# A change to a kernel

A Trainium2 kernel in raw Bass. Each change is traced through the code before it is run; then its result is given, and at the end why.

## The inputs

From the reference program:

~~~python
kernel_name = 'mk_xattn_ffn_d1_seqx_r4_0aba3b'
~~~

The reference program's inputs, by name, type and shape:

~~~text
x: float32 [32, 128, 256]
ctx_1024: float32 [32, 128, 256]
L0_xattn_Wq: float32 [256, 256]
L0_xattn_bq: float32 [256]
L0_xattn_Wk: float32 [256, 256]
L0_xattn_bk: float32 [256]
L0_xattn_Wv: float32 [256, 256]
L0_xattn_bv: float32 [256]
L0_xattn_Wd: float32 [256, 256]
L0_xattn_bd: float32 [256]
L0_ffn_w_red: float32 [256, 16]
L0_ffn_wg: float32 [8, 16]
L0_ffn_W1: float32 [8, 256, 512]
L0_ffn_b1: float32 [8, 512]
L0_ffn_W2: float32 [8, 512, 256]
L0_ffn_b2: float32 [8, 256]
~~~

## The kernel

This version passes the check below. Parts that the changes do not touch are left out, as marked.

~~~python
import concourse.bass as bass
from concourse import mybir
from contextlib import ExitStack
P = 128
C = 256
NH = 16
HD = C // NH
NT = 32
NTOK = NT * P
NE = 8
HID = 512
NG = 16
KC = C // P
KH = HID // P
NS = NT + NE - 1
NSP = NS + 1
EXT = C + NE
SC = EXT
RS = EXT + 1
NB_ = EXT + 2
ROW = EXT + 3
EPS = 1e-5
W1W = KC * HID + KH
# ... lines 24 to 30 stand in the diff
LAGSB = 4
NH2 = NT // 2
R1 = 20
# ... lines 34 to 44 left out
NEXT = LAST + 1 - FIRST
HALVES_IN = 0
DOUBLE = (0, 1)
# ... lines 48 to 59 stand in the diff
    first = t - HALVES_IN + sum(HALVES_IN <= d < t for d in DOUBLE)
    return range(first, first + 1 + (t in DOUBLE)) if HALVES_IN <= t < B2_IN else ()
def live(t):
# ... lines 63 to 69 stand in the diff
    row_scr = nc.dram_tensor("row_scr", [NTOK, ROW], f32, kind="Internal").ap()
    es = ExitStack()
    with es:
        def sb(name, shape, dt=f32):
            return es.enter_context(nc.sbuf_tensor(name, shape, dt))
        S = {n: es.enter_context(nc.semaphore(n)) for n in SEMS}
        w1b = sb("w1b", [P, NE, W1W])
        b2b = sb("b2b", [P, NE * C])
        w1f = w1b[:, :, :].rearrange("p e n -> p (e n)")
        w2 = sb("w2", [P, NE * KH * C])
        wA = sb("wA", [P, KC * (3 * C + NE)])
        wT = wA[:, :].rearrange("p (a n) -> p a n", a=KC)
        wD = sb("wD", [P, KC, EXT])
        gate = wT[:, :, 3 * C:3 * C + NE]
        bqkv = sb("bqkv", [P, 3, C])
        bdb = sb("bdb", [P, EXT])
        bdc = sb("bdc", [P, KC])
        ones = sb("ones", [P, P], bf16)
        ident = sb("ident", [P, P])
        mask = sb("mask", [P, NB])
# ... lines 90 to 99 left out
        pid = sb("pid", [P, 1])
        seg = sb("seg", [P, NE, NT])
        seg_a = sb("seg_a", [P, NE, R1])
# ... lines 103 to 111 stand in the diff
        kx = sb("kx", [P, 2, NH * P])
        ax = sb("ax", [P, NH * P])
        a2 = [sb(f"a2{k}", [P, C]) for k in range(2)]
        mx = sb("mx", [P, NH])
        sm = sb("sm", [P, NH])
        rsm = sb("rsm", [P, NH])
        oT = sb("oT", [P, KC, P])
        cat = [sb(f"cat{k}", [P, ROW]) for k in range(CR)]
        junk = sb("junk", [P, C])
# ... lines 121 to 127 stand in the diff
        glog = sb("glog", [P, NT, NE])
        gsc = sb("gsc", [P, CR, NE])
# ... lines 130 to 154 stand in the diff
        texp = sb("texp", [P, NSP], i32)
        ohe = oh[:, :, :].rearrange("p n e -> p e n")
        ohe_a = oh[:, 0:R1, :].rearrange("p n e -> p e n")
# ... lines 158 to 174 left out
        selr = [x0[:, 1152 * k:1152 * (k + 1)].bitcast(bf16).rearrange("p (r n) -> p r n", n=SELR)[:, :, 0:NH2]
                for k in range(2)]
        selk = [x0[:, 2304 + 720 * k:3024 + 720 * k].bitcast(bf16)[:, 0:3 * S2P * NH2]
# ... lines 178 to 185 left out
        ig = [sb(f"ig{k}", [P, 1], i32) for k in range(RB)]
        isc = [sb(f"isc{k}", [P, 1], i32) for k in range(YR)]
        gr = [r0[:, k * ROW:(k + 1) * ROW] for k in range(RB)]
        yo = [r0[:, RB * ROW + k * C:RB * ROW + (k + 1) * C] for k in range(YR)]
        w1s = [r1[:, k * W1W:(k + 1) * W1W] for k in range(2)]
        hT = [wA[:, k * HID:(k + 1) * HID].rearrange("p (k c) -> p k c", k=KH) for k in range(2)]
        gT = [wA[:, 2 * HID + k * C:2 * HID + (k + 1) * C].rearrange("p (a c) -> p a c", a=KC) for k in range(2)]
        xg = [r0[:, RB * ROW + (YR + 1 + k) * C:RB * ROW + (YR + 2 + k) * C] for k in range(2)]
        yb = [r0[:, RB * ROW + YR * C:RB * ROW + (YR + 1) * C], r1[:, 2 * W1W:2 * W1W + C]]
        held = sb("held", [P, 2])
        rsc = [sb(f"rsc{k}", [P, 1])[:, :] for k in range(2)]
        bH = [bKV, bL]
        def spread_heads(in_):
            return in_.unsqueeze(2).broadcast_to((P, NH, NB, HD))
        def block(t):
# ... lines 201 to 224 stand in the diff
                if live(a):
                    eng.wait_ge(S["qad"], a + 1)
                    eng.dma_start(qkv_scr[a], qkv[a % 2][:, :, :]).then_inc(S[f"st_q{a % 2}"], 16)
                if live(g):
                    eng.wait_ge(S["nb"], g + 1)
                    eng.wait_ge(S["rsd"], g + 1)
                    eng.wait_ge(S["score"], g + 1)
                    eng.dma_start(row_scr[g * P:(g + 1) * P, :], cat[g % CR][:, :]).then_inc(S[f"st_r{g % CR}"], 16)
                n = t + 5
# ... lines 234 to 245 stand in the diff
                    eng.wait_ge(S[f"st_q{a % 2}"], (a // 2 + 1) * 16)
                    if a > 1:
                        eng.wait_ge(S["kx"], a - 1)
                        eng.wait_ge(S["pad"], a - 1)
                    eng.dma_start(ql[a % 2][:, :, :], qkv_scr[a].rearrange("(b l) x c -> x b l c", b=NB)
# ... lines 251 to 254 left out
                if 0 <= m < B2_PARTS:
                    if m == 0:
                        eng.wait_ge(S["gxs"], 1)
                    h = NE * C // B2_PARTS
                    eng.dma_start(b2b[:, m * h:(m + 1) * h], b2.rearrange("e c -> (e c)").rearrange("(o n) -> o n", o=1)
# ... lines 260 to 276 stand in the diff
        def pool_constants(eng):
            eng.memset(pad[:, :, :], 0.0).then_inc(S["zeroed"], 1)
            eng.memset(ones[:, :], 1.0)
            eng.memset(tri[:, :], 0.0)
            eng.memset(seg_a[:, :, :], 1.0)
            eng.memset(seg[:, :, :], 1.0).then_inc(S["filled"], 1)
            eng.wait_ge(S["filled"], 3)
            eng.affine_select(out=tri[:, :], in_=tri[:, :], compare_op=ALU.is_gt, fill=-1.0, base=0,
# ... lines 285 to 293 left out
            eng.iota(pid[:, :], [[0, 1]], base=0, channel_multiplier=1,
                     allow_small_or_imprecise_dtypes=True).then_inc(S["const"], 1)
        def pool_norm(eng):
            eng.wait_ge(S["filled"], 2)
            eng.wait_ge(S["nmax"], 1)
            eng.tensor_tensor(nri[:, :], nrm[:, :], half8[:, :], ALU.pow).then_inc(S["gpow"], 1)
        def pool_attention(eng):
            for t in range(-1, LAST + 1):
# ... lines 302 to 318 stand in the diff
                    eng.tensor_copy(cat[d % CR][:, RS:RS + 1], rs[t % 3][:, 1:2]).then_inc(S["rsd"], 1)
                if t == -1:
                    pool_norm(eng)
                if t == 0:
                    pool_constants(eng)
                if live(z):
                    eng.wait_ge(S["mask"], 1)
                    eng.wait_ge(S[f"ld_q{z % 2}"], (z // 2 + 1) * 16)
# ... lines 327 to 333 stand in the diff
                        eng.wait_ge(S[done], count)
                    eng.tensor_tensor(block(kx[:, z % 2, :]), spread_heads(ql[z % 2][:, :, 0:HD]), mask_b,
                                      ALU.mult).then_inc(S["kx"], 1)
                if live(v):
                    if v == 0:
                        eng.wait_ge(S["ld_bd"], 16)
                        eng.wait_ge(S["gxs"], 1)
                    eng.wait_ge(S["qad"], v + 1)
                    eng.tensor_tensor(xt[:, v % XR, :], xt[:, v % XR, :], bdb[:, :], ALU.add).then_inc(S["xb"], 1)
# ... lines 343 to 352 left out
                eng.tensor_copy(isc[k][:, :], (idg if c < S1 else ids)[:, c:c + 1]).then_inc(S["isc"], 1)
# ... lines 354 to 359 left out
        def pool_gather(eng, a):
# ... lines 361 to 364 left out
            if a == S1:
                eng.wait_ge(S["idg"], 1)
                eng.wait_ge(S["ids"], 1)
                for k in range(CR):
                    eng.wait_ge(S[f"st_r{k}"], len(range(k, NT, CR)) * 16)
            if slotted(a):
# ... lines 371 to 373 left out
                eng.tensor_copy(ig[k][:, :], idg[:, a:a + 1]).then_inc(S["ig"], 1)
                eng.wait_ge(S["ig"], a + 1)
                if a >= RB:
                    eng.wait_ge(S["yo"], a + 1 - RB)
                eng.tensor_tensor(held[:, 0:1], half[:, :], half[:, :], ALU.add)
                eng.indirect_dma_start(gr[k], None, row_scr[0:R1 * P] if a < S1 else row_scr,
                                       bass.IndirectOffsetOnAxis(ap=ig[k][:, :], axis=0)
                                       ).then_inc(S[f"gat{k}"], 16)
# ... lines 382 to 419 stand in the diff
                              nri[:, :].unsqueeze(1).broadcast_to((P, KC, NE)), ALU.mult).then_inc(S["gate"], 1)
            eng.wait_ge(S["ident"], 1)
            eng.tensor_reduce(mask[:, :], ident[:, :].rearrange("p (x b) -> p b x", b=NB), AX,
                              ALU.add).then_inc(S["mask"], 1)
        def expand(eng, s1):
# ... lines 425 to 432 stand in the diff
                eng.wait_ge(S["ld_b"], 48)
            if a > 1:
                eng.wait_ge(S[f"st_q{a % 2}"], a // 2 * 16)
            for k in range(2):
                i_ = eng.tensor_tensor(qkv[a % 2][:, :, 2 * k * HD:(2 * k + 1) * HD], heads(bKV[:, k * C:(k + 1) * C], k),
                                       heads(bqkv[:, k, :], k), ALU.add)
            i_.then_inc(S["kvad"], 1)
        def vector_q(eng, a):
            eng.wait_ge(S["qq"], a + 1)
            eng.wait_ge(S["rs"], a + 1)
            eng.scalar_tensor_tensor(qkv[a % 2][:, :, HD:2 * HD], heads(bQ[:, 0:C], 0), rs[(a - 1) % 3][:, 0:1],
                                     heads(bqkv[:, 2, :], 0), ALU.mult, ALU.add)
            if a >= XR:
                eng.wait_ge(S["x2"], a - XR + 1)
            eng.tensor_copy(xt[:, a % XR, C:EXT], bQ[:, C:EXT]).then_inc(S["qad"], 1)
        def vector_attention(eng):
            for t in range(LAST + 1):
                a, s0, s1, w = t, t - 3, t - 4, t - 5
                if live(s1) and not live(a):
                    expand(eng, s1)
# ... lines 453 to 455 left out
                if a == 0:
                    eng.wait_ge(S["ld_bc"], 16)
                    eng.tensor_copy(bdm, bdc[:, :].unsqueeze(2).broadcast_to((P, KC, P))).then_inc(S["bdm"], 1)
                if a == 1:
# ... lines 460 to 470 stand in the diff
                    eng.wait_ge(S["mx"], s0 + 1)
                    eng.tensor_tensor(lg, lg, mx[:, :].unsqueeze(2).broadcast_to((P, NH, NH)),
                                      ALU.subtract).then_inc(S["lsub"], 1)
                if live(w):
                    eng.wait_ge(S["wd"], w + 1)
                    eng.wait_ge(S["xb"], w + 1)
                    if w >= CR:
                        eng.wait_ge(S[f"st_r{w % CR}"], w // CR * 16)
                    eng.tensor_tensor(cat[w % CR][:, 0:EXT], bY[:, 0:EXT], xt[:, w % XR, :],
                                      ALU.add).then_inc(S["x2"], 1)
                    eng.wait_ge(S["x2"], w + 1)
                    if w > 0:
                        eng.wait_ge(S["gsub"], w)
                    eng.tensor_reduce(gm[:, :], cat[w % CR][:, C:EXT], AX, ALU.max,
                                      negate=True).then_inc(S["gm"], 1)
# ... lines 486 to 495 left out
                    eng.tensor_reduce(sm[:, :], pr.rearrange("p (g j) -> p g j", g=NH), AX, ALU.add).then_inc(S["sm"], 1)
# ... lines 497 to 629 left out
                eng.tensor_scalar(texp[:, S1:NS], tsum, float(NE - 1), None, ALU.min).then_inc(S["texp"], 1)
# ... lines 631 to 636 left out
                eng.tensor_tensor(ids[:, S1:NS], emp, inv, ALU.add).then_inc(S["ids"], 1)
# ... lines 638 to 654 left out
        def vector_down(eng, s):
            b = s - 3
            if b == 0:
                eng.wait_ge(S["ld_b2"], 16 * B2_PARTS)
            if slotted(b):
                k = b % YR
                eb = eng.value_load(texp[0:1, b:b + 1], min_val=0, max_val=NE - 1)
                eng.reciprocal(rsc[b % 2], gr[b % RB][:, SC:SC + 1]).then_inc(S["rsc"], 1)
                eng.wait_ge(S["down"], b + 1)
                eng.tensor_tensor(yb[b % 2], bQ[:, 0:C], b2b[:, bass.ds(eb * C, C)], ALU.add).then_inc(S["yb"], 1)
                eng.wait_ge(S["yb"], b + 1)
# ... lines 666 to 668 left out
                eng.scalar_tensor_tensor(yo[k], yb[b % 2], rsc[b % 2], gr[b % RB][:, 0:C],
                                         ALU.mult, ALU.add).then_inc(S["yo"], 1)
        def moments(eng, k, w, in_):
            if k + (0, 7)[w] > 0:
                eng.wait_ge(S["rs"], k + (0, 7)[w])
            if w == 1 and k > 0:
                eng.wait_ge(S["nb"], k)
            eng.activation(junk[:, :], in_, ACT.Identity, scale=-1.0 / C,
                           accum_out=nm[:, w:w + 1]).then_inc(S[f"nm{w}"], 1)
# ... lines 678 to 727 stand in the diff
                    eng.wait_ge(S["rs"], t + 2)
                    r = rs[t % 3][:, 1:2]
                    eng.wait_ge(S["nm1"], d + 1)
                    eng.activation(cat[d % CR][:, NB_:NB_ + 1], nm[:, 1:2], ACT.Copy, scale=r).then_inc(S["nb"], 1)
                    eng.wait_ge(S["gsub"], d + 1)
                    if d < HOLD:
                        eng.activation(ge[:, :], glog[:, d, :], ACT.Exp, scale=r,
                                       accum_out=cat[d % CR][:, SC:SC + 1]).then_inc(S["score"], 1)
                    else:
                        eng.activation(gsc[:, d - HOLD, :], glog[:, d, :], ACT.Copy,
                                       scale=r).then_inc(S["scaled"], 1)
                if 0 <= t < 5:
                    scalar_ahead(eng, t)
                if live(z):
                    eng.wait_ge(S["zeroed"], 1)
                    eng.wait_ge(S[f"ld_q{z % 2}"], (z // 2 + 1) * 16)
                    if z > 2:
                        eng.wait_ge(S["pvo"], z - 2)
                    eng.activation(pad[:, z % 3, :].rearrange("p (w l i) -> p w l i", w=2, l=NH)[:, :, :, 0:HD],
                                   ql[z % 2][:, :, HD:].rearrange("p l (w i) -> p w l i", w=2),
                                   ACT.Copy).then_inc(S["pad"], 1)
                if live(s0):
                    eng.wait_ge(S["lsub"], s0 + 1)
                    if s0 > 0:
                        eng.wait_ge(S["norm"], s0)
                    eng.activation(pr, bL[:, 0:C], ACT.Exp, scale=HD ** -0.5).then_inc(S["exp"], 1)
                if t == NT + 2:
                    for s in SLOTS_AT[NT + 1]:
                        scalar_ffn(eng, s)
                if live(w):
                    eng.wait_ge(S["gm"], w + 1)
# ... lines 759 to 764 stand in the diff
                    eng.wait_ge(S["pvo"], s1 + 1)
                    if s1 > 0:
                        eng.wait_ge(S["wd"], s1)
                    eng.activation(oT[:, :, :].rearrange("p m (i b) -> p m i b", i=NH),
                                   bO[:, 0:C].rearrange("p (m b i) -> p m i b", m=KC, i=NH),
                                   ACT.Copy).then_inc(S["oT"], 1)
# ... lines 771 to 773 left out
                        scalar_ffn(eng, s)
            eng.wait_ge(S["scaled"], CR)
            for d in range(HOLD, NT):
# ... lines 777 to 782 stand in the diff
                k = n % RB
                eng.wait_ge(S[f"gat{k}"], (n // RB + 1) * 16)
                if n > 1:
                    eng.wait_ge(S["gtr"], n - 1)
                eng.activation(xg[n % 2], gr[k][:, 0:C], ACT.Identity, bias=gr[k][:, NB_:NB_ + 1],
                               scale=gr[k][:, RS:RS + 1]).then_inc(S["xg"], 1)
        def scalar_ffn(eng, s):
            a = s - 2
            if slotted(a):
# ... lines 792 to 794 left out
                for k in range(KH):
                    i_ = eng.activation(hT[a % 2][:, k, :], bH[a % 2][:, k * P:(k + 1) * P], ACT.Gelu,
                                        bias=w1s[a % 2][:, KC * HID + k:KC * HID + k + 1])
                i_.then_inc(S["gel"], 1)
# ... lines 799 to 853 stand in the diff
                for s in range(2):
                    for r in range(4):
                        l = 8 * m + 2 * r + s
                        i_ = eng.matmul(out_[32 * r:32 * (r + 1), m * P:(m + 1) * P],
                                        stat[:, 32 * l - 16 * s:32 * l - 16 * s + 32],
                                        moving[:, l * P:(l + 1) * P], start=(s == 0), stop=(s == 1))
            return i_
        def tensor_attention(eng):
            for t in range(LAST + 1):
                a, s0, s1, w = t, t - 3, t - 4, t - 5
                if t < 5:
                    tensor_project(eng, a)
                if live(s1) and not live(a):
                    tensor_turn(eng, t, s1)
                if live(s0):
                    eng.wait_ge(S["kx"], s0 + 1)
                    eng.wait_ge(S["pad"], s0 + 1)
                    if s0 > 0:
                        eng.wait_ge(S["exp"], s0)
                    blocks(eng, bL, pad[:, s0 % 3, 0:2 * C], kx[:, s0 % 2, :]).then_inc(S["qk"], 1)
                if t == ROUTE + 2:
                    eng.wait_ge(S["cnt_r"], 1)
                if live(w):
                    if w > 0:
# ... lines 878 to 884 stand in the diff
                    i_.then_inc(S["wd"], 1)
                if live(s1) and live(a):
                    tensor_turn(eng, t, s1)
                if live(a) and t >= 5:
# ... lines 889 to 894 stand in the diff
                if t == ROUTE + 7:
                    tensor_inverse_a(eng)
                if live(s1):
                    if s1 > 0:
                        eng.wait_ge(S["oT"], s1)
                    blocks(eng, bO, pad[:, s1 % 3, 2 * C:4 * C], ax[:, :]).then_inc(S["pvo"], 1)
# ... lines 901 to 906 left out
                if t < 4:
                    fill(eng, 10, bA)
                if t == NT + 5:
                    tensor_counts(eng)
        def tensor_project(eng, a):
            tensor_kv(eng, a)
# ... lines 913 to 934 stand in the diff
                i_ = eng.transpose(bA[:, k * P:(k + 1) * P], a2[s1 % 2][:, k * P:(k + 1) * P], ident[:, :])
# ... lines 936 to 950 stand in the diff
            eng.matmul(bA[:, C:C + NE * R1], tri[:, :], ohe_a, start=True, stop=True)
            eng.matmul(bY[:, EXT:EXT + NE * R1], ones[:, :], ohe_a, start=True, stop=True).then_inc(S["cnt_a"], 1)
        def tensor_inverse_a(eng):
            for n in range(R1):
# ... lines 955 to 957 left out
                i_ = eng.matmul(bA[:, C:C + 2 * S1], selr_a[k][:, :, n % NH1],
                                selk_a[k][:, 1:3, :, n % NH1].rearrange("p w k -> p (w k)"),
                                start=(n == 0), stop=(n == R1 - 1))
            i_.then_inc(S["invmm_a"], 1)
        def tensor_counts(eng):
# ... lines 963 to 968 stand in the diff
            eng.wait_ge(S["oT"], NT)
            for n in range(NT):
                k = n // NH2
                if n % NH2 == 0:
                    eng.wait_ge(S["selk"], k + 1)
                i_ = eng.matmul(bO[:, 0:3 * S2P], selr[k][:, :, n % NH2],
                                selk[k][:, :, :, n % NH2].rearrange("p w k -> p (w k)"),
                                start=(n == 0), stop=(n == NT - 1))
            i_.then_inc(S["invmm"], 1)
        def tensor_up(eng, s):
            a = s - 2
            if slotted(a):
                if a == 0:
                    eng.wait_ge(S["kvad"], NT)
                if a == 1:
                    eng.wait_ge(S["exp"], NT)
# ... lines 985 to 988 left out
                for k in range(KH):
                    for c in range(KC):
                        i_ = eng.matmul(bH[a % 2][:, k * P:(k + 1) * P],
                                        w1s[a % 2][:, c * HID + k * P:c * HID + (k + 1) * P],
                                        gT[a % 2][:, c, :], start=(c == 0), stop=(c == KC - 1))
                i_.then_inc(S["up"], 1)
        def tensor_rows(eng, s):
            n = s - 1
            if slotted(n):
# ... lines 998 to 1005 stand in the diff
        def tensor_down(eng, s):
            b = s - 3
            if b == 0:
                eng.wait_ge(S["texp_a"], 1)
                eng.wait_ge(S["ld_moe"], MOE)
            if b == S1:
                eng.wait_ge(S["texp"], 1)
            if slotted(b):
                eb = eng.value_load(texp[0:1, b:b + 1], min_val=0, max_val=NE - 1)
                if b > 0:
                    eng.wait_ge(S["yb"], b)
                else:
                    eng.wait_ge(S["qad"], NT)
                eng.wait_ge(S["gel"], b + 1)
                for k in range(KH):
                    i_ = eng.matmul(bQ[:, 0:C], hT[b % 2][:, k, :],
# ... lines 1022 to 1024 left out
        rv_a, rv = [0], [0]
# ... lines 1026 to 1053 left out
        def _(eng):
            tensor_setup(eng)
            tensor_attention(eng)
            for s in range(NEXT, NS + LAGSB):
                tensor_up(eng, s)
                tensor_rows(eng, s)
# ... lines 1060 to 1076 stand in the diff
    build(nc, *args, out)
    r = run_bass_kernel_spmd(nc, [arrays], core_ids=[0])
    return r.results[0]["out"].reshape(NT, P, C)
~~~

## The check

Each version is built for the chip and then run in the instruction-level simulator with its race detector on. The run must end, and the outputs must be finite and agree with the reference within bounds. A version can fail by a data race, a semaphore race, a deadlock, NaN or inf, wrong values, a read of memory that it has not written, or a refusal by the build. The simulator fills memory that was never written with NaN and refuses most reads of bytes that still belong to an earlier tile.

## Change 1, to the kernel above

~~~diff
--- before.py
+++ after.py
@@ -24,7 +24,7 @@
 NB = P // NH
 W3 = 3 * HD
 XR = 12
-CT = 6
+XC = 4
 CR = 5
 RB = 6
 YR = 4
@@ -48,12 +48,13 @@
 MOE = 16 * 4 * NE
 B2_IN = HALVES_IN + 4 * NE - len(DOUBLE)
 B2_PARTS = 4
+SHARE = 3
 SELR = NH2 + 2
 PIECES = (("oh_a", 1), ("rv_a", 5), ("rv_a", 10), ("rv_a", 13), ("texp_a", 1), ("selk_a", 1), ("taken_a", 1))
-SEMS = ("ld_xx ld_cc ld_x0 ld_x1 ld_x2 ld_c0 ld_c1 ld_c2 st_q0 st_q1 ld_q0 ld_q1 st_r0 st_r1 st_r2 st_r3 st_r4 ld_w0 ld_w1 ld_w2 ld_w3 ld_g ld_b ld_bd "
-        "ld_b1 ld_bc ld_moe ld_b2 pad0 filled ident iotas const zeroed mask nmax gpow wrt ctr0 ctr bdm gmm gate gx gxs "
-        "wtr wTk wTv wTq wTd wqs wqc gsq nr2 wgd wide tr_in xT qq kv kvad qad xb kx pad qk mx lsub exp sm rsm norm tr_a ax pvo oT wd x2 nb gm gsub "
-        "scaled score nm0 nm1 va0 va1 ve0 ve1 pw rs rsd oh cnt rv selr selp selk invmm texp idg ids ig isc yo yb "
+SEMS = ("ld_xx ld_cc ld_x0 ld_x1 ld_x2 ld_c0 ld_c1 st_q0 st_q1 ld_q0 ld_q1 st_r0 st_r1 st_r2 st_r3 st_r4 ld_wq ld_wkv ld_wd ld_wo ld_g ld_b ld_bd "
+        "ld_bc ld_moe ld_b2 filled ident iotas const zeroed mask nmax gpow ctr0 ctr bdm gmm gate gx gxs "
+        "wqs wTq gsq nr2 wide qq kv kvad qad xb kx pad qk mx lsub exp sm rsm norm tr_a ax axs pvo oT wd x2 nb gm gsub "
+        "scaled score nm0 nm1 va0 va1 ve rs rsd oh cnt rv selr selp selk invmm texp idg ids ig isc yo yb "
         "oh_a cnt_a cnt_r rv_a selr_a selp_a selk_a invmm_a texp_a idg_a taken_a "
         "gat0 gat1 gat2 gat3 gat4 gat5 xg sca0 sca1 sca2 sca3 w1s gT rsc up gtr gel down").split()
 def halves_at(t):
@@ -63,7 +64,7 @@
     return 0 <= t < NT
 def slotted(s):
     return 0 <= s < NS
-def build(nc, x, ctx_in, Wq, bq, Wk, bk, Wv, bv, Wd, bd, w_red, wg, W1, b1, W2, b2, out):
+def build(nc, x, xc, wkvT, wqT, wdT, Wd, bq, bk, bv, bd, bd_col, w_redT, wgT_in, wg, W1b, W2, b2, out):
     f32, bf16, i32 = mybir.dt.float32, mybir.dt.bfloat16, mybir.dt.int32
     ALU, ACT, AX = mybir.AluOpType, mybir.ActivationFunctionType, mybir.AxisListType.X
     qkv_scr = nc.dram_tensor("qkv_scr", [NT, P, NH, W3], f32, kind="Internal").ap()
@@ -103,9 +104,7 @@
         one8 = sb("one8", [P, NE])
         taken = sb("taken", [P, NE])
         xt = sb("xt", [P, XR, EXT])
-        ct = sb("ct", [P, CT, C])
         qsum = sb("qsum", [P, KC])
-        xcT = sb("xcT", [P, 4, P])
         qkv = [sb(f"qkv{k}", [P, NH, W3]) for k in range(2)]
         ql = [sb(f"ql{k}", [P, NH, W3]) for k in range(2)]
         pad = sb("pad", [P, 3, 4 * C])
@@ -121,7 +120,6 @@
         nm, va = (sb(n, [P, 2]) for n in ("nm", "va"))
         ve = sb("ve", [P, 2])
         rs = [sb(f"rs{k}", [P, 2]) for k in range(3)]
-        eps2 = sb("eps2", [P, 2])
         half2 = sb("half2", [P, 2])
         gm = sb("gm", [P, 1])
         ge = sb("ge", [P, NE])
@@ -130,25 +128,24 @@
         def bank(name):
             return es.enter_context(nc.psum_tensor(name, [P, 512], f32))
         bT, bQ, bKV, bO, bY, bA, bL, bX = (bank(n) for n in ("bT", "bQ", "bKV", "bO", "bY", "bA", "bL", "bX"))
-        wbank = (bO, bL, bA, bX)
         lg = bL[:, 0:C].rearrange("p (g j) -> p g j", g=NH)
         pr = bX[:, 0:C]
         def fl(t):
             return t[:, :, :].rearrange("p a b -> p (a b)")
         x0, x1 = fl(kx), fl(pad)
-        wst = [x0[:, 2048 + 512 * w:2560 + 512 * w].rearrange("p (a c) -> p a c", a=KC) for w in range(4)]
-        wrp, wrT = (b2b[:, k * C:(k + 1) * C].rearrange("p (a c) -> p a c", a=KC) for k in range(2))
+        wst = x0[:, 2048:2560].rearrange("p (a c) -> p a c", a=KC)
+        wrT = b2b[0:NG, 0:C]
+        mean = b2b[:, C:C + P]
         wrc = b2b[:, 4 * C:5 * C].rearrange("p (a c) -> p a c", a=KC)
         bdm = b2b[:, 5 * C:6 * C].rearrange("p (a c) -> p a c", a=KC)
         wgT = sb("wgT", [NG, NE])
         wsum = sb("wsum", [NG, 1])
-        wgd = b2b[0:NG, 3 * C:3 * C + P]
         wgb, wgs = (b2b[:, 2 * C + k * P:2 * C + (k + 1) * P] for k in range(2))
         nr2, nrm, nri = (sb(n, [P, NE]) for n in ("nr2", "nrm", "nri"))
         warm = sb("warm", [P, 2])
-        b1s = sb("b1s", [NE * KH, P])
         r0 = sb("r0", [P, 3800])[:, :]
         r1 = sb("r1", [P, 2 * W1W + C])[:, :]
+        xcT = r1[:, 0:XC * 4 * P].rearrange("p (n a c) -> p n a c", n=XC, a=4)
         oh = sb("oh", [P, NT, NE], bf16)
         idg = sb("idg", [P, NSP], i32)
         ids = sb("ids", [P, NSP], i32)
@@ -201,24 +198,23 @@
             return t.rearrange("p (l b i) -> p l b i", l=NH, b=NB)
         mask_b = mask[:, :].unsqueeze(1).unsqueeze(3).broadcast_to((P, NH, NB, HD))
         def sync_setup(eng):
-            for w, src in ((1, Wk), (2, Wv), (0, Wq)):
-                eng.dma_start(wst[w], src.rearrange("(a p) c -> p a c", p=P)).then_inc(S[f"ld_w{w}"], 16)
+            eng.dma_start(wT[:, :, 0:2 * C], wkvT).then_inc(S["ld_wkv"], 16)
+            eng.dma_start(wT[:, :, 2 * C:3 * C], wqT).then_inc(S["ld_wq"], 16)
             for k, src in enumerate((bk, bv, bq)):
                 eng.dma_start(bqkv[:, k, :], src.rearrange("(o n) -> o n", o=1).broadcast_to((P, C))
                               ).then_inc(S["ld_b"], 16)
         def sync_setup_output(eng):
-            eng.dma_start(wst[3], Wd.rearrange("(a p) c -> p a c", p=P)).then_inc(S["ld_w3"], 16)
+            eng.dma_start(wst, Wd.rearrange("(a p) c -> p a c", p=P)).then_inc(S["ld_wo"], 16)
+            eng.dma_start(wD[:, :, 0:C], wdT).then_inc(S["ld_wd"], 16)
             eng.dma_start(bdb[:, 0:C], bd.rearrange("(o n) -> o n", o=1).broadcast_to((P, C))).then_inc(S["ld_bd"], 16)
-            eng.dma_start(b1s[:, :], b1.rearrange("e (k p) -> (e k) p", p=P)).then_inc(S["ld_b1"], 16)
         def expert(eng, m, lo, hi):
             n = m % NE
             if m < NE:
-                eng.dma_start(w1b[:, n, lo * HID:hi * HID].rearrange("p (k h) -> p k h", h=HID),
-                              W1[n].rearrange("(k p) h -> p k h", p=P)[:, lo:hi, :]).then_inc(S["ld_moe"], 16)
+                lo, hi = lo * HID, hi * HID + (KH if hi == KC else 0)
+                eng.dma_start(w1b[:, n, lo:hi], W1b[n][:, lo:hi]).then_inc(S["ld_moe"], 16)
             else:
-                lo, hi = 2 * lo, 2 * hi
-                eng.dma_start(w2[:, (n * KH + lo) * C:(n * KH + hi) * C].rearrange("p (k c) -> p k c", c=C),
-                              W2[n].rearrange("(k p) c -> p k c", p=P)[:, lo:hi, :]).then_inc(S["ld_moe"], 16)
+                lo, hi = 2 * lo * C, 2 * hi * C
+                eng.dma_start(w2[:, n * KH * C + lo:n * KH * C + hi], W2[n][:, lo:hi]).then_inc(S["ld_moe"], 16)
         def sync_attention(eng):
             for t in range(-3, LAST + 1):
                 a, g = t, t - 7
@@ -234,12 +230,12 @@
                 if live(n) and n % 2 == 0:
                     if n >= XR:
                         eng.wait_ge(S["x2"], n - XR + 2)
-                    if n >= CT:
-                        eng.wait_ge(S["tr_in"], n - CT + 2)
-                    eng.dma_start(xt[:, n % XR:n % XR + 2, 0:C], x[n:n + 2].rearrange("n p c -> p n c")
-                                  ).then_inc(S[f"ld_x{n // 2 % 3}"], 16)
-                    eng.dma_start(ct[:, n % CT:n % CT + 2, :], ctx_in[n:n + 2].rearrange("n p c -> p n c")
-                                  ).then_inc(S[f"ld_c{n // 2 % 3}"], 16)
+                    eng.dma_start(xt[:, n % XR:n % XR + 2, 0:C], x[n // 2]).then_inc(S[f"ld_x{n // 2 % 3}"], 16)
+                c = t + 3 if t > 0 else t + 5 if t == -3 else NT
+                if live(c) and c % 2 == 0:
+                    if c >= XC:
+                        eng.wait_ge(S["qq"], c - XC + 2)
+                    eng.dma_start(xcT[:, c % XC:c % XC + 2, :, :], xc[c // 2]).then_inc(S[f"ld_c{c // 2 % 2}"], 16)
                 if t == -3:
                     sync_setup_output(eng)
                 if live(a):
@@ -260,17 +256,16 @@
                                   [:, m * h:(m + 1) * h].broadcast_to((P, h))).then_inc(S["ld_b2"], 16)
         def pool_setup(eng):
             eng.memset(ident[:, :], 0.0).then_inc(S["filled"], 1)
+            eng.memset(mean, -1.0 / C)
             eng.memset(half[:, :], -0.5)
             eng.memset(half2[:, :], -0.5)
             eng.memset(half8[:, :], -0.5)
-            eng.memset(eps2[:, :], EPS)
             eng.memset(nm[:, :], 0.0)
             eng.memset(va[:, :], 0.0)
             eng.memset(ve[:, :], 1.0).then_inc(S["filled"], 1)
             eng.wait_ge(S["filled"], 1)
             eng.affine_select(out=ident[:, :], in_=ident[:, :], compare_op=ALU.not_equal, fill=1.0,
                               base=0, pattern=[[-1, P]], channel_multiplier=1).then_inc(S["ident"], 1)
-            eng.memset(wrp, 0.0).then_inc(S["pad0"], 1)
             eng.iota(io_r1[:, :], [[1, P]], base=0, channel_multiplier=0, allow_small_or_imprecise_dtypes=True)
             eng.iota(io_k1[:, :], [[P, NSP]], base=0, channel_multiplier=0,
                      allow_small_or_imprecise_dtypes=True).then_inc(S["iotas"], 1)
@@ -302,17 +297,19 @@
                 n, v, d, z = t + 1, t - 2, t - 6, t - 2
                 if live(n) or live(d):
                     if live(n):
-                        eng.wait_ge(S["ve0"], n + 1)
+                        eng.wait_ge(S["va0"], n + 1)
                         if n > 2:
                             eng.wait_ge(S["qad"], n - 2)
                     if live(d):
-                        eng.wait_ge(S["ve1"], d + 1)
+                        eng.wait_ge(S["va1"], d + 1)
                         if d > 2:
                             eng.wait_ge(S["nb"], d - 2)
                             if d - 3 < HOLD:
                                 eng.wait_ge(S["score"], d - 2)
                             else:
                                 eng.wait_ge(S["scaled"], d - 2 - HOLD)
+                    eng.tensor_scalar(ve[:, :], va[:, :], 1.0 / C, EPS, ALU.mult, ALU.add).then_inc(S["ve"], 1)
+                    eng.wait_ge(S["ve"], t + 2)
                     eng.tensor_tensor(rs[t % 3][:, :], ve[:, :], half2[:, :], ALU.pow).then_inc(S["rs"], 1)
                 if live(d):
                     eng.wait_ge(S["rs"], t + 2)
@@ -327,7 +324,6 @@
                     if z > 1:
                         eng.wait_ge(S["qk"], z - 1)
                     if z == 1:
-                        eng.wait_ge(S["wTd"], 1)
                         eng.wait_ge(S["gx"], 1)
                     if 0 <= t - ROUTE - 1 < len(PIECES):
                         done, count = PIECES[t - ROUTE - 1]
@@ -382,38 +378,25 @@
         def pool_end(eng):
             for k in range(YR):
                 eng.wait_ge(S[f"sca{k}"], len(range(k, NS, YR)) * 16)
-        def weight_place(w):
-            dst = wD[:, :, 0:C] if w == 3 else wT[:, :, (2, 0, 1)[w] * C:((2, 0, 1)[w] + 1) * C]
-            return dst, wbank[w][:, :].rearrange("p (a c) -> p a c", a=KC)
         def vector_setup(eng):
             eng.wait_ge(S["iotas"], 1)
             for wide, row, n in ((io_r, io_r1, P), (io_k, io_k1, NSP)):
                 eng.tensor_copy(wide[:, :, :], row[:, :].unsqueeze(2).broadcast_to((P, n, NT // 2))
                                 ).then_inc(S["wide"], 1)
-            eng.wait_ge(S["wtr"], 1)
-            eng.tensor_copy(*weight_place(1)).then_inc(S["wTk"], 1)
-            eng.wait_ge(S["ld_w0"], 16)
-            eng.tensor_reduce(qsum[:, :], wst[0], AX, ALU.add, negate=True).then_inc(S["wqs"], 1)
-            eng.wait_ge(S["wqs"], 1)
-            eng.scalar_tensor_tensor(wst[0], qsum[:, :].unsqueeze(2).broadcast_to((P, KC, C)), 1.0 / C, wst[0],
-                                     ALU.mult, ALU.add).then_inc(S["wqc"], 1)
-            eng.wait_ge(S["ld_g"], 32)
+            eng.wait_ge(S["ld_g"], 48)
             eng.tensor_tensor(wgs, wgb, wgb, ALU.mult).then_inc(S["gsq"], 1)
             eng.wait_ge(S["gsq"], 1)
             eng.tensor_reduce(nr2[:, :], wgs.rearrange("p (e g) -> p e g", e=NE), AX,
                               ALU.add).then_inc(S["nr2"], 1)
             eng.wait_ge(S["nr2"], 1)
             eng.tensor_scalar(nrm[:, :], nr2[:, :], 1e-8, None, ALU.max).then_inc(S["nmax"], 1)
-            eng.wait_ge(S["ident"], 1)
-            eng.tensor_tensor(wgd.rearrange("p (e g) -> p e g", e=NE), wgb[0:NG].rearrange("p (e g) -> p e g", e=NE),
-                              ident[0:NG, 0:NG].unsqueeze(1).broadcast_to((NG, NE, NG)), ALU.mult).then_inc(S["wgd"], 1)
-            eng.wait_ge(S["wgd"], 1)
-            eng.tensor_reduce(wgT[:, :], wgd.rearrange("p (e g) -> p e g", e=NE), AX, ALU.add)
-            eng.wait_ge(S["wrt"], 1)
-            eng.tensor_reduce(wsum[:, :], bY[0:NG, 0:C], AX, ALU.add, negate=True).then_inc(S["ctr0"], 1)
+            eng.tensor_reduce(wsum[:, :], wrT, AX, ALU.add, negate=True).then_inc(S["ctr0"], 1)
             eng.wait_ge(S["ctr0"], 1)
             eng.scalar_tensor_tensor(wrc[0:NG, :, :].rearrange("p a c -> p (a c)"), wsum[:, :].broadcast_to((NG, C)),
-                                     1.0 / C, bY[0:NG, 0:C], ALU.mult, ALU.add).then_inc(S["ctr"], 1)
+                                     1.0 / C, wrT, ALU.mult, ALU.add).then_inc(S["ctr"], 1)
+            eng.wait_ge(S["wqs"], 1)
+            eng.tensor_tensor(wT[:, :, 2 * C:3 * C], wT[:, :, 2 * C:3 * C],
+                              bX[:, 0:C].unsqueeze(1).broadcast_to((P, KC, C)), ALU.add).then_inc(S["wTq"], 1)
             eng.wait_ge(S["gpow"], 1)
             eng.wait_ge(S["gmm"], 1)
             eng.tensor_tensor(gate, bY[:, C:C + KC * NE].rearrange("p (a e) -> p a e", a=KC),
@@ -425,8 +408,11 @@
             eng.wait_ge(S["tr_a"], s1 + 1)
             if s1 > 0:
                 eng.wait_ge(S["pvo"], s1)
-            eng.tensor_tensor(block(ax[:, :]), spread_heads(bA[:, 0:C].rearrange("p (l i) -> p l i", l=NH)),
-                              mask_b, ALU.mult).then_inc(S["ax"], 1)
+            eng.tensor_tensor(block(ax[:, :])[:, :, SHARE:, :],
+                              bA[:, 0:C].rearrange("p (l i) -> p l i", l=NH).unsqueeze(2)
+                              .broadcast_to((P, NH, NB - SHARE, HD)),
+                              mask[:, SHARE:].unsqueeze(1).unsqueeze(3).broadcast_to((P, NH, NB - SHARE, HD)),
+                              ALU.mult).then_inc(S["ax"], 1)
         def vector_kv(eng, a):
             eng.wait_ge(S["kv"], a + 1)
             if a == 0:
@@ -460,11 +446,8 @@
                     eng.wait_ge(S["gx"], 1)
                     eng.wait_ge(S["ld_bd"], 16)
                     eng.tensor_copy(bdb[:, C:EXT], bY[:, 304:304 + NE])
-                    eng.tensor_copy(wD[:, :, C:EXT], bY[:, 320:320 + KC * NE].rearrange("p (a e) -> p a e", a=KC))
-                    eng.tensor_copy(w1b[:, :, KC * HID:], bY[:, 352:352 + NE * KH]
-                                    .rearrange("p (e k) -> p e k", e=NE)).then_inc(S["gxs"], 1)
-                    eng.wait_ge(S["wtr"], 4)
-                    eng.tensor_copy(*weight_place(3)).then_inc(S["wTd"], 1)
+                    eng.tensor_copy(wD[:, :, C:EXT], bY[:, 320:320 + KC * NE].rearrange("p (a e) -> p a e", a=KC)
+                                    ).then_inc(S["gxs"], 1)
                 if live(s0):
                     eng.wait_ge(S["qk"], s0 + 1)
                     eng.tensor_reduce(mx[:, :], lg, AX, ALU.max).then_inc(S["mx"], 1)
@@ -678,50 +661,30 @@
             eng.wait_ge(S[f"nm{w}"], k + 1)
             eng.activation(junk[:, :], in_, ACT.Square, bias=nm[:, w:w + 1],
                            accum_out=va[:, w:w + 1]).then_inc(S[f"va{w}"], 1)
-            eng.wait_ge(S[f"va{w}"], k + 1)
-            eng.activation(ve[:, w:w + 1], va[:, w:w + 1], ACT.Identity,
-                           bias=eps2[:, w:w + 1], scale=1.0 / C).then_inc(S[f"ve{w}"], 1)
-        def scalar_turned(eng, a):
-            eng.wait_ge(S["tr_in"], a + 1)
-            if a > 0:
-                eng.wait_ge(S["kv"], a)
-                eng.wait_ge(S["qq"], a)
-            eng.activation(xcT[:, :, :], bT[:, :].rearrange("p (a c) -> p a c", a=2 * KC),
-                           ACT.Copy).then_inc(S["xT"], 1)
         def scalar_ahead(eng, t):
             n = t + 2
-            if live(t + 1) and t < 4:
-                scalar_turned(eng, t + 1)
             if live(n):
                 eng.wait_ge(S[f"ld_x{n // 2 % 3}"], (n // 6 + 1) * 16)
                 moments(eng, n, 0, xt[:, n % XR, 0:C])
-            if live(t + 1) and t >= 4:
-                scalar_turned(eng, t + 1)
-        def scalar_weight(eng, k, w, done):
-            eng.wait_ge(S["wtr"], k)
-            eng.activation(*weight_place(w), ACT.Copy).then_inc(S[done], 1)
         def scalar_attention(eng):
-            eng.dma_start(ct[:, 0, :], ctx_in[0]).then_inc(S["ld_cc"], 16)
-            eng.dma_start(xt[:, 0, 0:C], x[0]).then_inc(S["ld_xx"], 16)
-            eng.wait_ge(S["pad0"], 1)
-            eng.dma_start(wrp[:, :, 0:NG], w_red.rearrange("(a p) g -> p a g", p=P)).then_inc(S["ld_g"], 16)
-            eng.dma_start(wgb, wg.rearrange("e g -> (e g)").rearrange("(o n) -> o n", o=1)
-                          .broadcast_to((P, NE * NG))).then_inc(S["ld_g"], 16)
             with nc.allow_non_contiguous_dma("bd by columns, 256 elements"):
-                eng.dma_start(ct[:, 1, :], ctx_in[1]).then_inc(S["ld_c0"], 16)
-                eng.dma_start(xt[:, 1, 0:C], x[1]).then_inc(S["ld_x0"], 16)
-                eng.dma_start(bdc[:, :], bd.rearrange("(a p) -> p a", p=P)).then_inc(S["ld_bc"], 16)
+                eng.dma_start(xcT[:, 0, :, :], xc[0][:, 0, :, :]).then_inc(S["ld_cc"], 16)
+                eng.dma_start(xt[:, 0, 0:C], x[0][:, 0, :]).then_inc(S["ld_xx"], 16)
+                eng.dma_start(wrT, w_redT).then_inc(S["ld_g"], 16)
+                eng.dma_start(wgT[:, :], wgT_in).then_inc(S["ld_g"], 16)
+                eng.dma_start(wgb, wg.rearrange("e g -> (e g)").rearrange("(o n) -> o n", o=1)
+                              .broadcast_to((P, NE * NG))).then_inc(S["ld_g"], 16)
+                eng.dma_start(xcT[:, 1, :, :], xc[0][:, 1, :, :]).then_inc(S["ld_c0"], 16)
+                eng.dma_start(xt[:, 1, 0:C], x[0][:, 1, :]).then_inc(S["ld_x0"], 16)
+                eng.dma_start(bdc[:, :], bd_col).then_inc(S["ld_bc"], 16)
             eng.wait_ge(S["filled"], 2)
             eng.activation(warm[:, 0:1], half[:, :], ACT.Exp)
             for t in range(-2, LAST + 1):
                 a, z, s0, s1, w, d = t, t - 2, t - 3, t - 4, t - 5, t - 6
                 if t == -2:
-                    scalar_turned(eng, 0)
-                    scalar_weight(eng, 2, 2, "wTv")
-                if t == -1:
                     eng.wait_ge(S["ld_xx"], 16)
                     moments(eng, 0, 0, xt[:, 0, 0:C])
-                    scalar_weight(eng, 3, 0, "wTq")
+                if t == -1:
                     eng.wait_ge(S["ld_x0"], 16)
                     moments(eng, 1, 0, xt[:, 1, 0:C])
                 if live(d):
@@ -759,6 +722,8 @@
                     eng.activation(glog[:, w, :], cat[w % CR][:, C:EXT], ACT.Identity,
                                    bias=gm[:, :]).then_inc(S["gsub"], 1)
                     moments(eng, w, 1, cat[w % CR][:, 0:C])
+                if live(s1):
+                    scalar_expand(eng, s1)
                 if t >= 5:
                     scalar_ahead(eng, t)
                 if live(s1):
@@ -777,6 +742,14 @@
                 eng.activation(ge[:, :], gsc[:, d - HOLD, :], ACT.Exp,
                                accum_out=cat[d % CR][:, SC:SC + 1]).then_inc(S["score"], 1)
                 eng.wait_ge(S["score"], d + 1)
+        def scalar_expand(eng, s1):
+            eng.wait_ge(S["tr_a"], s1 + 1)
+            if s1 > 0:
+                eng.wait_ge(S["pvo"], s1)
+            for b in range(SHARE):
+                i_ = eng.activation(block(ax[:, :])[:, :, b, :], bA[:, 0:C].rearrange("p (l i) -> p l i", l=NH), ACT.Copy,
+                                    scale=mask[:, b:b + 1])
+            i_.then_inc(S["axs"], 1)
         def scalar_rows(eng, s):
             n = s - 1
             if slotted(n):
@@ -799,55 +772,28 @@
         def fill(eng, n, bank_=bX):
             for _ in range(n):
                 eng.transpose(bank_[:, 0:P], ident[:, :], ident[:, :])
-        def weight_transposes(eng, w):
-            eng.wait_ge(*((S["wqc"], 1) if w == 0 else (S[f"ld_w{w}"], 16)))
-            for a in range(KC):
-                for c in range(KC):
-                    i_ = eng.transpose(wbank[w][:, c * C + a * P:c * C + (a + 1) * P],
-                                       wst[w][:, a, c * P:(c + 1) * P], ident[:, :])
-            i_.then_inc(S["wtr"], 1)
         def tensor_setup(eng):
             eng.wait_ge(S["ident"], 1)
-            fill(eng, 12)
-            weight_transposes(eng, 1)
-            tensor_turned(eng, 0)
-            fill(eng, 4)
-            weight_transposes(eng, 2)
-            fill(eng, 6)
-            weight_transposes(eng, 0)
-            eng.wait_ge(S["pad0"], 1)
-            eng.wait_ge(S["ld_g"], 32)
+            fill(eng, 16)
+        def tensor_weights(eng):
+            eng.wait_ge(S["ld_wq"], 16)
             for k in range(KC):
-                i_ = eng.transpose(bY[:, k * P:(k + 1) * P], wrp[:, k, :], ident[:, :])
-            i_.then_inc(S["wrt"], 1)
-        def tensor_weights_gate(eng):
+                i_ = eng.matmul(bX[:, 0:C], mean, wT[:, k, 2 * C:3 * C], start=(k == 0), stop=(k == KC - 1))
+            i_.then_inc(S["wqs"], 1)
             eng.wait_ge(S["ctr"], 1)
             for k in range(KC):
                 i_ = eng.matmul(bY[:, C + k * NE:C + (k + 1) * NE], wrc[0:NG, k, :], wgT[:, :], start=True, stop=True)
             i_.then_inc(S["gmm"], 1)
-        def tensor_turned(eng, a):
-            if a > 0:
-                eng.wait_ge(S[f"ld_x{a // 2 % 3}"], (a // 6 + 1) * 16)
-                eng.wait_ge(S[f"ld_c{a // 2 % 3}"], (a // 6 + 1) * 16)
-                eng.wait_ge(S["xT"], a)
-            else:
-                eng.wait_ge(S["ld_xx"], 16)
-                eng.wait_ge(S["ld_cc"], 16)
-            for k in range(KC):
-                eng.transpose(bT[:, k * P:(k + 1) * P], xt[:, a % XR, k * P:(k + 1) * P], ident[:, :])
-            for k in range(KC):
-                i_ = eng.transpose(bT[:, (KC + k) * P:(KC + k + 1) * P], ct[:, a % CT, k * P:(k + 1) * P],
-                                   ident[:, :])
-            i_.then_inc(S["tr_in"], 1)
         def tensor_kv(eng, a):
             if a > 0:
                 eng.wait_ge(S["kvad"], a)
+                eng.wait_ge(S[f"ld_c{a // 2 % 2}"], (a // 4 + 1) * 16)
             else:
-                eng.wait_ge(S["wTk"], 1)
-                eng.wait_ge(S["wTv"], 1)
-            eng.wait_ge(S["xT"], a + 1)
+                eng.wait_ge(S["ld_wkv"], 16)
+                eng.wait_ge(S["ld_cc"], 16)
             for k in range(KC):
-                i_ = eng.matmul(bKV[:, :], xcT[:, KC + k, :], wT[:, k, 0:2 * C], start=(k == 0), stop=(k == KC - 1))
+                i_ = eng.matmul(bKV[:, :], xcT[:, a % XC, KC + k, :], wT[:, k, 0:2 * C], start=(k == 0),
+                                stop=(k == KC - 1))
             i_.then_inc(S["kv"], 1)
         def blocks(eng, out_, stat, moving):
             for m in range(KC):
@@ -878,7 +824,7 @@
                         eng.wait_ge(S["x2"], w)
                     else:
                         eng.wait_ge(S["gxs"], 1)
-                        eng.wait_ge(S["wTd"], 1)
+                        eng.wait_ge(S["ld_wd"], 16)
                     eng.wait_ge(S["oT"], w + 1)
                     for k in range(KC):
                         i_ = eng.matmul(bY[:, 0:EXT], oT[:, k, :], wD[:, k, :], start=(k == 0), stop=(k == KC - 1))
@@ -889,6 +835,7 @@
                     tensor_project(eng, a)
                 if live(s1):
                     eng.wait_ge(S["ax"], s1 + 1)
+                    eng.wait_ge(S["axs"], s1 + 1)
                 if t == ROUTE + 1:
                     eng.wait_ge(S["x2"], w + 1)
                     tensor_counts_a(eng)
@@ -913,22 +860,20 @@
             if a > 0:
                 eng.wait_ge(S["qad"], a)
             else:
-                tensor_weights_gate(eng)
+                tensor_weights(eng)
                 eng.wait_ge(S["gate"], 1)
                 eng.wait_ge(S["wTq"], 1)
             for k in range(KC):
-                i_ = eng.matmul(bQ[:, 0:EXT], xcT[:, k, :], wT[:, k, 2 * C:3 * C + NE], start=(k == 0),
+                i_ = eng.matmul(bQ[:, 0:EXT], xcT[:, a % XC, k, :], wT[:, k, 2 * C:3 * C + NE], start=(k == 0),
                                 stop=(k == KC - 1))
             i_.then_inc(S["qq"], 1)
-            if live(a + 1):
-                tensor_turned(eng, a + 1)
             if a == 1:
                 tensor_gate(eng)
-                weight_transposes(eng, 3)
         def tensor_turn(eng, t, s1):
             eng.wait_ge(S["norm"], s1 + 1)
             if s1 > 0:
                 eng.wait_ge(S["ax"], s1)
+                eng.wait_ge(S["axs"], s1)
             if t == ROUTE + 8:
                 eng.wait_ge(S["idg_a"], 1)
             for k in range(KC):
@@ -936,15 +881,14 @@
             i_.then_inc(S["tr_a"], 1)
         def tensor_gate(eng):
             eng.wait_ge(S["bdm"], 1)
-            eng.wait_ge(S["ld_b1"], 16)
-            eng.wait_ge(S["ld_w3"], 16)
+            eng.wait_ge(S["ld_wo"], 16)
             for k in range(KC):
                 eng.matmul(bY[:, 304:304 + NE], bdm[:, k, :], gate[:, k, :], start=(k == 0), stop=(k == KC - 1))
             for c in range(KC):
                 for k in range(KC):
-                    eng.matmul(bY[:, 320 + c * NE:320 + (c + 1) * NE], wst[3][:, k, c * P:(c + 1) * P], gate[:, k, :],
-                               start=(k == 0), stop=(k == KC - 1))
-            eng.transpose(bY[:, 352:352 + NE * KH], b1s[:, :], ident[0:NE * KH, 0:NE * KH]).then_inc(S["gx"], 1)
+                    i_ = eng.matmul(bY[:, 320 + c * NE:320 + (c + 1) * NE], wst[:, k, c * P:(c + 1) * P], gate[:, k, :],
+                                    start=(k == 0), stop=(k == KC - 1))
+            i_.then_inc(S["gx"], 1)
         def tensor_counts_a(eng):
             eng.wait_ge(S["oh_a"], 1)
             eng.wait_ge(S["const"], 1)
@@ -963,6 +907,7 @@
             eng.wait_ge(S["oh"], 1)
             eng.wait_ge(S["x2"], NT)
             eng.wait_ge(S["ax"], NT)
+            eng.wait_ge(S["axs"], NT)
             eng.matmul(bY[:, 0:NT * NE], tri[:, :], ohe, start=True, stop=True)
             eng.matmul(bA[:, 0:NT * NE], ones[:, :], ohe, start=True, stop=True).then_inc(S["cnt"], 1)
         def tensor_inverse(eng):
@@ -998,8 +943,6 @@
                 eng.wait_ge(S["xg"], n + 1)
                 if n > 0:
                     eng.wait_ge(S["gT"], n)
-                else:
-                    eng.wait_ge(S["xT"], NT)
                 for k in range(KC):
                     i_ = eng.transpose(bT[:, k * P:(k + 1) * P], xg[n % 2][:, k * P:(k + 1) * P], ident[:, :])
                 i_.then_inc(S["gtr"], 1)
@@ -1060,17 +1003,40 @@
                 tensor_down(eng, s)
                 if s == NEXT + 2:
                     tensor_inverse(eng)
-_INS = ["x", "ctx_1024", "L0_xattn_Wq", "L0_xattn_bq", "L0_xattn_Wk", "L0_xattn_bk", "L0_xattn_Wv",
-        "L0_xattn_bv", "L0_xattn_Wd", "L0_xattn_bd", "L0_ffn_w_red", "L0_ffn_wg", "L0_ffn_W1",
-        "L0_ffn_b1", "L0_ffn_W2", "L0_ffn_b2"]
+def laid_out(inputs, np):
+    def blocks(w, n):
+        return w.reshape(n, P, -1).transpose(1, 0, 2)
+    i = {k.replace("L0_xattn_", "").replace("L0_ffn_", ""): np.asarray(v) for k, v in inputs.items()}
+    x, ctx = i["x"], i["ctx_1024"]
+    xc = np.stack((x.reshape(NT, P, KC, P), ctx.reshape(NT, P, KC, P)), 2).transpose(0, 4, 2, 3, 1)
+    return {
+        "x": x.reshape(NT // 2, 2, P, C).transpose(0, 2, 1, 3),
+        "xc": xc.reshape(NT // 2, 2, P, 4, P).transpose(0, 2, 1, 3, 4),
+        "wkvT": np.concatenate((blocks(i["Wk"].T, KC), blocks(i["Wv"].T, KC)), 2),
+        "wqT": blocks(i["Wq"].T, KC),
+        "wdT": blocks(i["Wd"].T, KC),
+        "Wd": i["Wd"],
+        "bq": i["bq"],
+        "bk": i["bk"],
+        "bv": i["bv"],
+        "bd": i["bd"],
+        "bd_col": i["bd"].reshape(KC, P).T,
+        "w_redT": i["w_red"].T,
+        "wgT": i["wg"].T,
+        "wg": i["wg"],
+        "W1b": np.concatenate((i["W1"].reshape(NE, KC, P, HID).transpose(0, 2, 1, 3).reshape(NE, P, KC * HID),
+                               i["b1"].reshape(NE, KH, P).transpose(0, 2, 1)), 2),
+        "W2": i["W2"].reshape(NE, KH, P, C).transpose(0, 2, 1, 3).reshape(NE, P, KH * C),
+        "b2": i["b2"],
+    }
 def kernel(**inputs):
     import numpy as np
     import concourse.bacc as bacc
     from concourse.bass_utils import run_bass_kernel_spmd
     nc = bacc.Bacc("TRN2", target_bir_lowering=False, num_devices=1)
     arrays, args = {}, []
-    for name in _INS:
-        a = np.ascontiguousarray(inputs[name])
+    for name, laid in laid_out(inputs, np).items():
+        a = np.ascontiguousarray(laid)
         arrays[f"in_{name}"] = a
         args.append(nc.dram_tensor(f"in_{name}", a.shape, mybir.dt.from_np(a.dtype), kind="ExternalInput").ap())
     out = nc.dram_tensor("out", [NTOK, C], mybir.dt.float32, kind="ExternalOutput").ap()
~~~

### Trace

1. Hunks in order.
   - CT goes and XC=4 comes. SHARE=3. Semaphores `axs`, `ve`, `ld_wq`, `ld_wkv`, `ld_wd` and `ld_wo` come; `tr_in`, `xT`, `wtr`, `ve0`, `ve1` and others go.
   - `ct`, old `xcT`, `eps2` and `b1s` go. New `xcT` is a view of `r1`. `wst`, `wrT` and `mean` are views of `x0` and `b2b`.
   - Sync loads pre-laid weights, x pairs and transposed pairs `xc`.
   - Pool computes `ve` from `va`.
   - Vector setup centres Wq through bX. `expand` is split between Vector and Scalar on bA and `ax`.
   - Scalar loses `scalar_turned` and the `va` wait in `moments`, and gains `scalar_expand`.
   - Tensor loses its input transposes and waits on `axs`.
   - The host lays out the inputs.

2. Do the host layouts match? `x[n // 2]` is [P,2,C], the shape of `xt[:, n % XR:n % XR + 2, 0:C]`. `xc[c // 2]` is [P,2,4,P], with x blocks at 0,1 and ctx blocks at 2,3. `tensor_kv` reads `KC + k` and the q matmul reads `k`. W1b rows hold 1024+4=1028=W1W elements, with b1 as [P,KH] at the end. A half with hi=2 takes columns 512:1028. W2 halves are 0:512 and 512:1024. All agree with the old views.

3. Does `xcT` fit? 4·4·128=2048 elements against 2·1028+256=2312 in `r1`. It overlaps `w1s`. The writer of `w1s`, and the definitions of other early views, are in left-out lines, so this stays unjudged. SBUF use shrinks by `ct` (6144 bytes) and more.

4. Context ring. At t=-3, c=2 goes on `ld_c1`. At t=1, c=4 waits `qq`≥2 and goes on `ld_c0`. At t=3, c=6 waits `qq`≥4 and goes on `ld_c1`. The last is c=30 at t=27. `tensor_kv` waits (a//4+1)·16: tile 1 16, tiles 2 and 3 16, tiles 4 and 5 32. Could tile 4's increments meet tile 1's wait? `qq`≥2 follows `tensor_kv(1)`, which took that wait. The counts are sound.

5. x ring: the `tr_in` wait is gone. n=6 is issued at t=1 on `ld_x0`, which tile 1 also uses. Sync has first waited `qad`≥2. `vector_q(1)` waited `rs`≥2, Pool at t=0 waited `va0`≥2, and Scalar's moments(1) follow `ld_x0`≥16. n=8 at t=3 follows `qad`≥4 likewise. For n≥12 `x2` protects the slot.

6. Setup. Is `mean` written before its matmul? Its memset precedes the affine_select that raises `ident`, which Tensor waits for. The matmuls give -1/C times the sum over both input blocks, on every output partition. Vector adds that after `wqs`, with one PSUM operand, and Tensor waits `wTq`. `wrT`, `wgT` and `wgb` raise `ld_g` to 48. Wd's staging in kx slot 1 is kept until z==1 waits `gx`. The `b2b` loads wait `gxs`, after all these readers.

7. `ve`: Pool reads both columns of `va` while waiting perhaps for one. At t=5 it waits `va0`≥7 only. Scalar's first write of column 1 is moments(0,1), which waits `rs`≥7, and Pool's t=5 pow raises exactly t+2=7. In a middle trip t=20, d=14 waits `va1`≥15, and moments(15,1) waits `rs`≥22, raised at t=20. Column 0: moments(22,0) also waits `rs`≥22. The last trip t=37 waits `va1`≥32. `ve` counts t+2 each trip. No overlap on `va` or `ve`.

8. `moments` lost `eng.wait_ge(S[f"va{w}"], k + 1)`, and that line also fenced `junk`. At t=5 the order on Scalar is Square of moments(0,1) writing `junk`, then `scalar_expand(1)`, then Identity of moments(7,0) writing `junk`. The latter waits `rs`≥7. Pool t=5 waited `va0`≥7, with d=-1 not live, so `va1` is not covered. At t=20, `rs`≥22 covers `va1`≥15, while Square of w=15 raises it to 16. `tr_a` and `pvo` do not depend on that Square either. Thus two writes of `junk` have no completion wait between them. ScalarE is a strict FIFO, so whether the detector counts this pair is open. The tail's `eng.wait_ge(S["score"], d + 1)` between two writes of `ge` suggests that such pairs matter.

9. The split expand. Vector waits `tr_a`≥s1+1 and `pvo`≥s1, then reads `bA[:, 0:C]`. Scalar waits the same two values and reads `bA[:, 0:C]`, three times. First trip: t=4, s1=0, both after `tr_a`≥1. Their `ax` bytes are disjoint: b=0..2 against b=3..7, [P,16,16] pieces against [P,16,5,16]. Copy with a [P,1] scale is a form already in use, and `mask` reaches Scalar through kx, qk and lsub.

10. Does anything order the two reads of bank bA? `ax` and `axs` are waited for only by Tensor. Vector never waits on `axs` for the same s1, nor Scalar on `ax`. Both engines cover all four quadrants. The Trainium skill's PSUM page says that two engines on one bank and quadrant at once collide, a ScalarE read against a VectorE read included, and that colliding readers mostly get wrong data. A middle trip, t=20, s1=16, has the same shape. The overlap is the very aim of the split.

11. Remaining places. `tensor_turn` waits `ax` and `axs` before rewriting bA. The pvo matmul waits both at s1+1. `tensor_counts` waits both at NT. For deadlock at t=20: wd(15) needs oT from Scalar t=19, then `tr_a`(16) releases both expanders, then pvo, then oT(16). No cycle. `tensor_rows` drops `xT`, and bT has no other printed user left. The read of bX for Wq ends before `wTq`, hence before any `pr` write.

12. Weighing. Layouts, rings and semaphore counts hold. The deciding fault is the pair of unordered Scalar and Vector accesses to bank bA from s1=0 on, met first at t=4. The bare `junk` rewrite from t=5 is second. Both fall in the race class. What remains uncertain is whether the simulator counts read against read in a bank; if it does not, and same-queue rewrites are let through, the values look right. The forecast is a conflict report on bA.

Verdict before the run: it fails with a data race (chance of passing: 46 in 100).

### Result

The version failed with a data race.

~~~text
PsumBankConflict: PSUM bank conflict (core 0): Activation READ(bA) and the earlier DVE READ(bA) both use PSUM bank 5, partitions 0-31, and nothing orders them: the earlier instruction is DVE instruction #37 and engine Activation is only synchronized with DVE instructions through #36.
Prior Instruction I-1732 : DVE TensorTensor wait:S[tr_a]>=1 out=[dt.float32@ax_set+48:[[2048, 128], [128, 16], [1, 80]]] in=[dt.float32@bA_set:[[512, 128], [16, 16], [0, 5], [1, 16]], dt.float32@mask_set+3:[[8, 128], [0, 16], [1, 5], [0, 16]]] op=AluOpType.mult  update:S[ax]++1
Current Instruction I-4447 : ACT Activation wait:S[tr_a]>=1 out=[dt.float32@ax_set:[[2048, 128], [128, 16], [1, 16]]] in=[dt.float32@bA_set:[[512, 128], [1, 256]], 0, dt.float32@mask_set:[[8, 128], [1, 1]], 0] func=ActivationFunctionType.Copy 
~~~

## Trying a fix

Steps 9 and 10 found this fault. DVE instruction #37 is the Vector half with `update:S[ax]++1`. Activation I-4447 is `scalar_expand`, behind only `S[tr_a]>=1`, synchronized through #36; both read bA, bank 5. Scalar lacks a wait on `ax`; step 8's `junk` pair also needs one.

~~~diff
--- before.py
+++ after.py
@@ -666,4 +666,6 @@
             if live(n):
                 eng.wait_ge(S[f"ld_x{n // 2 % 3}"], (n // 6 + 1) * 16)
+                if t >= 5:
+                    eng.wait_ge(S["va1"], t - 4)
                 moments(eng, n, 0, xt[:, n % XR, 0:C])
         def scalar_attention(eng):
@@ -744,4 +746,5 @@
                 eng.wait_ge(S["score"], d + 1)
         def scalar_expand(eng, s1):
+            eng.wait_ge(S["ax"], s1 + 1)
             eng.wait_ge(S["tr_a"], s1 + 1)
             if s1 > 0:
~~~

Scalar reads bA only after Vector's read, and the next `tr_a` still follows `axs`. The opposite order could deadlock, since Vector's drain trips expand before `gm`, which Scalar awaits first. `va1` reaches t - 4 from the same trip's Square, so that wait can always end. The remaining risk is a hidden conflict between `xcT` and `w1s` in `r1`, whose writer is left out, or a left-out Vector read of bA. Chance of passing: 77 in 100.

The patched version passed the check.

The run shows that the two added waits together suffice for the check; the patched version was not run on a chip. The patch cures the fault by serializing the two reads: the split of the work stays, their overlap is given up. Scalar's `tr_a` and `pvo` waits in `scalar_expand` are now implied by `ax` and could go. The two hunks were not run apart, so "also needs one" for `junk` is not proven. The `r1` and left-out bA risks were stated as open.

## Why change 1 failed

The deciding rule is in the Trainium skill's PSUM page, and the message agrees with it: two engines may not access one bank and quadrant at once, reads against reads included. Disjoint outputs do not help. Before the change, Vector alone made this expansion from bA. A chip would be harmed where the two reads overlap, since the page measures error 1004 and mostly wrong data for colliding readers.

The trace in hindsight. Step 10 decided it. The result settles the doubt of step 12 about bA: the simulator does count read against read in a bank.

Step 8's `junk` pair was never run without a wait: the bank conflict stopped the first run, and the patched version orders the pair by `va1`. In the original kernel the removed `va` wait protected it. Whether the detector would report the bare pair stays open, and step 8's inference from the `score` wait was a guess. Step 3 left the overlap of `xcT` and `w1s` unjudged; the patched version passed with it in place. Step 11 spoke of printed users of bT only.

To carry over. When any two of TensorE, ScalarE and VectorE access the same PSUM bank and quadrant, check that a semaphore orders their accesses, even if both only read and their outputs are disjoint.
